# Masked cross-attention followed by a mixture-of-experts feed-forward block

A Trainium2 kernel in raw Bass, and a series of changes to it. Each change is traced through the code, then its result is given.

The kernel takes 32 batch entries as 16 pairs in four groups of four, and each body but the first and the last runs attention for one group beside the feed-forward of the group before it. PE does all matmuls and transposes into eight PSUM banks, ACT copies, exponentiates and applies relu, DVE masks, normalises and splits, Pool takes powers, low halves and expert sums, and SP moves data. Each feed-forward has 36 up units (nine experts of four), and `step(g, n)` issues up unit n and down unit n - LAG; PLAN spreads the 39 steps over four quarters in three runs each. Hidden values pass through `Hh` and `Hl`, rings of HR = 4 slots, and the expert outputs alternate between `YB[0]` and `YB[1]`, the latter also serving as `MB` for transposes and projections. Semaphores that count by pair, unit or group order the engines.

## The inputs

The reference program's inputs, by name, type and shape:

~~~text
x: float32 [32, 56, 128]
ctx_1024: float32 [32, 1500, 128]
mask_Bx1xS2_ik1: int32 [32, 1, 1500]
L0_xattn_Wq: float32 [128, 128]
L0_xattn_bq: float32 [128]
L0_xattn_Wk: float32 [128, 128]
L0_xattn_bk: float32 [128]
L0_xattn_Wv: float32 [128, 128]
L0_xattn_bv: float32 [128]
L0_xattn_Wo: float32 [128, 128]
L0_xattn_bo: float32 [128]
L0_xattn_g0: float32 [128]
L0_xattn_beta0: float32 [128]
L0_ffn_norm_weight: float32 [128]
L0_ffn_router_w: float32 [8, 128]
L0_ffn_sw1: float32 [128, 512]
L0_ffn_sb1: float32 [512]
L0_ffn_sw2: float32 [512, 128]
L0_ffn_sb2: float32 [128]
L0_ffn_ew1: float32 [8, 128, 512]
L0_ffn_eb1: float32 [8, 512]
L0_ffn_ew2: float32 [8, 512, 128]
L0_ffn_eb2: float32 [8, 128]
~~~

## The kernel

This version passes the check below. Parts that the changes do not touch are left out, as marked.

~~~python
import concourse.bass as bass
from concourse import mybir
from contextlib import ExitStack
F32 = mybir.dt.float32
F32R = mybir.dt.float32r
BF16 = mybir.dt.bfloat16
I32 = mybir.dt.int32
ALU = mybir.AluOpType
ACT = mybir.ActivationFunctionType
AX = mybir.AxisListType
P = 128
B, SQ, D = 32, 56, 128
SK = 1500
HID = 512
NE = 8
NX = NE + 1
HALF = 64
PAIRS = B // 2
GP = 4
GROUPS = PAIRS // GP
GT = GP * 2 * SQ
PT2 = 2 * SQ
KC = (SK + P - 1) // P
KF = KC - 1
KT = SK - KF * P
SC = 3
SN = SK // SC
MC = HID // P
UNITS = NX * MC
LAG = 3
STEPS = UNITS + LAG
HR = 4
SCALE = 1.0 / float(D) ** 0.5
MASKED = -1.0e30
LN_EPS = 1e-5
RMS_EPS = 1e-8
PLAN = [(0, 2, 4), (5, 3, 3), (5, 3, 3), (5, 4, 2)]
assert sum(map(sum, PLAN)) == STEPS
FROM = [sum(map(sum, PLAN[:q])) for q in range(GP)]
POOL_LO = [0, 1, 3]
DVE_HI = [2, 4] + [FROM[q] + PLAN[q][0] + i for q in range(1, GP) for i in range(1, 4) if FROM[q] + PLAN[q][0] + i < UNITS]
def build(nc, x, ctx_in, ctxT_in, mask, mats_d, cols_d, rows_d, sw1, sw2, sb2, ew1, ew2, eb2, out):
    es = ExitStack()
    with es:
        def sb(name, shape, dt=F32):
            return es.enter_context(nc.sbuf_tensor(name, shape, dt))
        def ps(name, shape, dt=F32):
            return es.enter_context(nc.psum_tensor(name, shape, dt))
        def sem(name):
            return es.enter_context(nc.semaphore(name))
        mbias_d = nc.dram_tensor("mbias_scratch", [B, SK], BF16, kind="Internal").ap()
        comb_d = nc.dram_tensor("comb_scratch", [GROUPS, NE * GT], F32, kind="Internal").ap()
        mats = sb("mats_sb", [P, 5 * P])
        WqT_s, WkT_s, WvT_s, Wo_s, ident = (mats[:, i * P:(i + 1) * P] for i in range(5))
        rows = sb("rows_sb", [P, 3 * D])
        bo_bc, g0_bc, beta_bc = (rows[:, i * D:(i + 1) * D] for i in range(3))
        X = sb("X_sb", [P, PAIRS, D])
        ctxT = sb("ctxT_sb", [P, 2, 2, SK])
        ctxN = sb("ctxN_sb", [P, 2, 2, KC, D])
        mb = sb("mb_sb", [P, 2, SK], BF16)
        S = sb("S_sb", [P, SK])
        PT = sb("PT_sb", [P, KC, P])
        wh = sb("wh_sb", [P, NX, 2 * HID], F32R)
        wl = sb("wl_sb", [P, NX, 2 * HID], F32R)
        comb_bc = sb("comb_bc_sb", [P, NE * GT])
        qT = sb("qT_sb", [P, GP * P])
        xn0 = sb("xn0_sb", [P, GP, D])
        xn0T = sb("xn0T_sb", [P, GP * P])
        y_last = xn0T[:, :].rearrange("p (c h) -> p c h", h=HALF)
        xn = sb("xn_sb", [P, GP, D])
        xT = sb("xT_sb", [P, GT])
        xh = sb("xh_sb", [P, GT], F32R)
        xl = sb("xl_sb", [P, GT], F32R)
        Hf = sb("Hf_sb", [P, 2, GT])
        Hh = sb("Hh_sb", [P, HR, GT], F32R)
        Hl = sb("Hl_sb", [P, HR, GT], F32R)
        acc = sb("acc_sb", [P, GP, 2, HALF])
        tmp = sb("tmp_sb", [P, 2, GT])
        o1 = sb("o1_sb", [P, D])
        o1T = sb("o1T_sb", [P, P])
        a1f = sb("a1f_sb", [P, 4 * D], BF16)
        a1 = a1f[:, 0:2 * D].bitcast(F32)
        a2 = a1f[:, 2 * D:4 * D].bitcast(F32)
# ... lines 84 to 88 left out
        prod = sb("prod_sb", [P, 3])
        cols = sb("cols_sb", [P, 4 + NE + UNITS])
        bq_c, bk_c, bv_c, nw_c = (cols[:, i:i + 1] for i in range(4))
        rwT = cols[:, 4:4 + NE]
        b1 = cols[:, 4 + NE:4 + NE + UNITS]
        b2 = sb("b2_sb", [NE + 1, D])
        combT = sb("combT_sb", [NE + 1, GP * 2, HALF])
        combJ = sb("combJ_sb", [NE * GP, PT2])
        mi = S[:, 0:B * SK // P].bitcast(I32)
# ... lines 98 to 130 left out
        SB_ = [ps(f"S{c}_ps", [P, 512]) for c in range(SC)]
        UB = [ps(f"U{c}_ps", [P, 512]) for c in range(2)]
        YB = [ps(f"Y{c}_ps", [P, 512]) for c in range(2)]
        MB = YB[1]
        OM = ps("O_ps", [P, 512])
        OB, AB, RB = OM[:, 0:D], OM[:, D:2 * D], OM[:, 2 * D:3 * D]
# ... lines 137 to 205 left out
        downed = sem("downed")
        y_read = sem("y_read")
        acc_added = sem("acc_added")
        out_made = sem("out_made")
        out_sent = sem("out_sent")
        dve_step = sem("dve_step")
        def run_bodies(eng, body):
            body("first", 0)
            with eng.Fori(1, GROUPS - 1) as g:
                body("mid", g)
            body("late", GROUPS - 1)
            body("last", GROUPS)
        def has(kind, what):
            if what == "attn":
                return kind != "last"
            if what == "ffn":
                return kind != "first"
            if what == "next_q":
                return kind in ("first", "mid")
        def hi_by_dve(n):
            return n in DVE_HI
        def lo_by_pool(n):
            return n in POOL_LO
        def hi_made(f, n):
            mine = [i for i in range(UNITS) if hi_by_dve(i)]
            return h_hi, f * len(mine) + mine.index(n) + 1
        def lo_made(f, n):
            before = sum(i <= n for i in POOL_LO)
            if lo_by_pool(n):
                return h_split_pool, f * len(POOL_LO) + before
            return h_split, f * (UNITS - len(POOL_LO)) + n + 1 - before
        def weighed_at(n):
            e, late = (n - LAG + 1) // MC - 1, (n - LAG + 1) % MC
            return e if e >= 1 and late == (2 if e == 1 else 0) else 0
        def raw_weights(e):
            return comb_bc[:, (e % 3) * 2 * HID:(e % 3 + 1) * 2 * HID]
        def thirds(q):
            k = {1: 0, 2: 1, GP: 2}.get(q)
            return [] if k is None else list(range(k * NX // 3, (k + 1) * NX // 3))
        def steps_of(q):
            n, out_ = sum(map(sum, PLAN[:q])), []
            for a in PLAN[q]:
                out_.append(list(range(n, n + a)))
                n += a
            return out_
        block = es.enter_context(nc.Block())
        def pair_in(sem_list, g, q, per, ahead=0):
            q += ahead
            return sem_list[q % 2], per * (g * (GP // 2) + q // 2 + 1)
        @block.sync
        def _(sp):
# ... lines 257 to 265 left out
            def load_x(g0, g1):
                sp.wait_ge(x_cleared, 2)
                for b in range(2):
                    sp.dma_start(X[b * HALF:b * HALF + SQ, g0 * GP:g1 * GP, :], xv[b][:, g0 * GP:g1 * GP, :])\
                        .then_inc(x1_in if g0 == 1 else x_rest_in, 16)
            def load_T(p, slot):
                sp.dma_start(ctxT[:, slot, :, :], ctxT_in[bass.ds(p * 2, 2), :, :].rearrange("b d k -> d b k"))\
                    .then_inc(ctxT_here[slot], 16)
            def load_mb(p, slot):
                for b in range(2):
                    sp.dma_start(mb[b * HALF:(b + 1) * HALF, slot, :],
                                 mbias_d[bass.ds(p * 2 + b, 1), :].broadcast_to([HALF, SK]))\
                        .then_inc(mb_here[slot], 16)
            def load_N(p, slot):
                src = ctx_in[bass.ds(p * 2, 2), :, :]
                sp.dma_start(ctxN[:, slot, :, 0:KF, :],
                             src[:, 0:KF * P, :].rearrange("b (k c) d -> k b c d", c=KF)).then_inc(ctxN_here[slot], 16)
                sp.dma_start(ctxN[0:KT, slot, :, KF, :],
                             src[:, KF * P:SK, :].rearrange("b k d -> k b d")).then_inc(ctxN_here[slot], 16)
# ... lines 285 to 302 left out
            def body(kind, g):
                for q in range(GP):
                    p = g * GP + q
                    more = has(kind, "attn") and not (kind == "late" and q >= 2)
                    if q == 1 and has(kind, "ffn"):
                        f = g - 1
                        sp.wait_ge(combJ_made, g)
                        sp.dma_start(comb_d[bass.ds(f, 1), :].rearrange("o (r t) -> (o r) t", t=PT2), combJ[:, :])\
                            .then_inc(comb_out, 16)
                        if kind == "mid":
                            sp.wait_ge(w_split, NX)
                        sp.wait_ge(comb_out, g * 16)
                        for part, here in ((slice(0, 2 * GT), comb_here), (slice(2 * GT, NE * GT), comb_rest_here)):
                            sp.dma_start(comb_bc[:, part], comb_d[bass.ds(f, 1), part]
                                         .broadcast_to([P, part.stop - part.start])).then_inc(here, 16)
                        sp.dma_start(combT[0:NE, :, 0:SQ], comb_d[bass.ds(f, 1), :]
                                     .rearrange("o (e c i) -> (o e) c i", e=NE, i=SQ)).then_inc(combT_here, 16)
                    if more:
                        sp.wait_ge(scored, (p + 1) * SC)
                        load_T(p + 2, q % 2)
                        sp.wait_ge(masked, (p + 1) * SC)
                        load_mb(p + 2, q % 2)
                    if kind == "first" and q == 0:
                        load_x(1, 2)
                    if kind == "first" and q < 3:
                        load_weights(q)
                    if kind == "first" and q == GP - 1:
                        sp.wait_ge(pv_done, p)
                        load_N(p + 1, (q + 1) % 2)
                    if more and not (kind == "first" and q == GP - 2):
                        sp.wait_ge(pv_done, p + 1)
                        load_N(p + 2, q % 2)
                if kind == "first":
                    load_x(2, GROUPS)
                    sp.wait_ge(combT_clear, 1)
                    sp.dma_start(b2[0:NE, :], eb2).then_inc(b2_here, 16)
                    sp.dma_start(b2[NE:NE + 1, :], sb2.rearrange("(o d) -> o d", o=1)).then_inc(b2_here, 16)
                if has(kind, "ffn"):
                    f = g - 1
                    sp.wait_ge(out_made, g + 1)
                    for b in range(2):
                        sp.dma_start(ov[b][:, bass.ds(f * GP, GP), :],
                                     X[b * HALF:b * HALF + SQ, bass.ds(f * GP, GP), :]).then_inc(out_sent, 16)
            run_bodies(sp, body)
            sp.wait_ge(out_sent, GROUPS * 32)
        def has_before(kind, q):
            return q > 0 and has(kind, "attn")
        def pair_of(t, p):
            return t[:, bass.ds(p, 1), :].rearrange("p o d -> p (o d)")
        @block.gpsimd
        def _(pool):
# ... lines 354 to 360 left out
            def next_rstd(at):
                pool.wait_ge(x0_stat, at)
                pool.tensor_tensor(rs0[:, :], ve0[:, :], mneg[:, :], ALU.pow).then_inc(x0_rstd, 1)
            def next_x(g, at, pairs=range(GP)):
                pool.wait_ge(x0_norm, at)
                pool.wait_ge(rows_in, 16)
                for j in pairs:
                    xj = pair_of(X, g * GP + j)
                    pool.tensor_tensor(xj, xj, beta_bc[:, :], ALU.add).then_inc(xb_made, 1)
            next_rstd(1)
            next_x(0, 1)
            def split_lo(e):
                pool.wait_ge(w_hi, e + 1)
                pool.tensor_tensor(wl[:, e, :], raw_weights(e), wh[:, e, :].bitcast(F32), ALU.subtract)\
                    .then_inc(w_split, 1)
            def rstd1(g, q):
                p1 = g * GP + q
                pool.wait_ge(a_stat, p1)
                pool.tensor_tensor(rs1[:, :], ve1[:, :], mneg[:, 0:1], ALU.pow).then_inc(a_rstd, 1)
            def rstd2(g, q):
                p1 = g * GP + q
                pool.wait_ge(x1_stat, p1)
                pool.tensor_tensor(rs2[:, :], ve2[:, :], mneg[:, 0:1], ALU.pow).then_inc(x1_rstd, 1)
            def add_expert(g, e):
                f = g - 1
                pool.wait_ge(y_read, f * NX + e + 1)
                if e > 1:
                    pool.wait_ge(acc_added, f * (NE - 1) + e - 1)
                a = acc[:, :, :, 0:SQ].rearrange("p j b i -> p (j b) i")
                pool.tensor_tensor(a, a, tmp[:, e % 2, :].rearrange("p (c i) -> p c i", i=SQ), ALU.add)\
                    .then_inc(acc_added, 1)
            def body(kind, g):
                for q in range(GP):
                    if has_before(kind, q):
                        rstd1(g, q)
                        if kind == "first" and q == 2:
                            next_x(g + 1, g + 2)
                        if kind == "first":
                            for e in thirds(q)[0:2]:
                                split_lo(e)
                        if kind == "first" and q == 1:
                            next_rstd(g + 2)
                        rstd2(g, q)
                        if kind == "first":
                            for e in thirds(q)[2:3]:
                                split_lo(e)
                    if q == 2 and kind == "mid":
                        next_rstd(g + 2)
                    if has(kind, "ffn"):
                        for i, n in enumerate(sum(steps_of(q), [])):
                            if kind == "mid" and q == GP - 1 and i < GP:
                                next_x(g + 1, g + 2, [i])
                            if lo_by_pool(n):
                                pool.wait_ge(relued, (g - 1) * UNITS + n + 1)
                                if hi_by_dve(n):
                                    pool.wait_ge(*hi_made(g - 1, n))
                                pool.tensor_tensor(Hl[:, n % HR, :], Hf[:, n % 2, :], Hh[:, n % HR, :].bitcast(F32),
                                                   ALU.subtract).then_inc(h_split_pool, 1)
                            if 1 <= weighed_at(n) < NE:
                                add_expert(g, weighed_at(n))
                if has(kind, "attn"):
                    rstd1(g, GP)
                    rstd2(g, GP)
                if kind == "first":
                    for e in thirds(GP):
                        split_lo(e)
            run_bodies(pool, body)
        @block.tensor
        def _(pe):
            mm, tr = pe.matmul, pe.transpose
            pe.wait_ge(mats_in, 32)
            pe.wait_ge(dve_init, 3)
            mm(SB_[0][:, 0:D], WqT_s, WkT_s, start=True, stop=True).then_inc(setup_mm, 1)
            mm(UB[0][:, 0:1], WkT_s, bq_c, start=True, stop=True)
            mm(UB[0][:, 1:2], WqT_s, bk_c, start=True, stop=True)
            mm(UB[0][:, 2:3], bq_rep, bk_c, start=True, stop=True).then_inc(setup_mm, 1)
            mm(SB_[1][:, 0:D], WvT_s, Wo_s, start=True, stop=True).then_inc(setup_mm, 1)
            mm(SB_[2][:, 0:D], bv_rep, Wo_s, start=True, stop=True).then_inc(setup_mm, 1)
            def next_q(g1):
                pe.wait_ge(x0_norm, g1)
                if not isinstance(g1, int) or g1 > 2:
                    pe.wait_ge(y_read, (g1 - 3) * NX + 6)
                for j in range(GP):
                    last = tr(MB[:, j * P:(j + 1) * P], xn0[:, j, :], ident)
                last.then_inc(xn0_turned, 1)
            def next_q2(g1):
                pe.wait_ge(xn0T_made, g1)
                mm(MB[:, :], Wqk[:, :], xn0T[:, :], start=True, stop=True).then_inc(q_projected, 1)
            def next_c(g1):
                for j in range(GP):
                    last = mm(RB[:, j:j + 1], xn0T[:, j * P:(j + 1) * P], prod[:, 1:2], start=True, stop=True)
                last.then_inc(c_projected, 1)
            def scores(kind, g, q, ahead):
                qn = (q + ahead) % GP
# ... lines 455 to 458 left out
                for c in range(SC):
                    if ahead:
                        pe.wait_ge(p_copied, (p - 1) * SC + c + 1)
                    for b in range(2):
                        last = mm(SB_[c][b * HALF:(b + 1) * HALF, 0:SN],
                                  qT[:, qn * P + b * HALF:qn * P + (b + 1) * HALF],
                                  ctxT[:, qn % 2, b, c * SN:(c + 1) * SN], start=True, stop=True)
                    last.then_inc(scored, 1)
            next_q(1)
            pe.wait_ge(setup_ev, 4)
            next_q2(1)
            next_c(1)
            scores("first", 0, 0, 0)
            def turn_p(g, q):
                p = g * GP + q
                pe.wait_ge(exped, (p + 1) * SC)
                for c in range(SC):
                    for i in range(4):
                        k = c * 4 + i
                        if k < KF:
                            last = tr(SB_[c][:, i * P:(i + 1) * P], S[:, k:KF * P:KF], ident)
                        else:
                            last = tr(SB_[c][0:KT, i * P:(i + 1) * P], S[:, KF * P:SK], ident)
                    last.then_inc(p_turned, 1)
            def route(g):
                pe.wait_ge(xT_made, g)
                for j in range(GP):
                    last = mm(MB[0:PT2, j * NE:(j + 1) * NE], xT[:, j * PT2:(j + 1) * PT2], rwT,
                              start=True, stop=True)
                last.then_inc(routed, 1)
            def step(g, n):
                f = g - 1
                if n < UNITS:
                    e, m = n // MC, n % MC
                    if n == 0:
                        pe.wait_ge(x_split, g)
                    if m == 0:
                        pe.wait_ge(w_split, e + 1)
                    if n >= 2:
                        pe.wait_ge(relued, f * UNITS + n - 1)
                    u = UB[n % 2][:, 0:GT]
                    w1 = slice(m * P, (m + 1) * P)
                    mm(u, wh[:, e, w1], xh[:, :], start=True, stop=False)
                    mm(u, wh[:, e, w1], xl[:, :], start=False, stop=False)
                    mm(u, wl[:, e, w1], xh[:, :], start=False, stop=True).then_inc(upped, 1)
                u = n - LAG
                if u >= 0:
                    e, m, r = u // MC, u % MC, u % HR
                    if m == 0 and e == 1:
                        pe.wait_ge(combJ_made, g)
                    if m == 0 and e > 1:
                        pe.wait_ge(y_read, f * NX + e - 1)
                    pe.wait_ge(*lo_made(f, u))
                    y = YB[e % 2][:, 0:GT]
                    w2 = slice(HID + m * D, HID + (m + 1) * D)
                    mm(y, wh[:, e, w2], Hh[:, r, :], start=(m == 0), stop=False)
                    mm(y, wh[:, e, w2], Hl[:, r, :], start=False, stop=False)
                    i = mm(y, wl[:, e, w2], Hh[:, r, :], start=False, stop=(m == MC - 1))
                    i.then_inc(downed, 1)
            def pv(kind, g, q):
                p, slot = g * GP + q, q % 2
                pe.wait_ge(*pair_in(ctxN_here, g, q, 32))
                if not (kind == "first" and q == 0):
                    pe.wait_ge(a1_made, p)
                if q == GP - 1 and has(kind, "next_q"):
                    pe.wait_ge(cq_made, g + 2)
                for k in range(KC):
                    if k == 8 and q == 0 and has(kind, "ffn"):
                        route(g)
                    if k == 10 and q == 0 and has(kind, "ffn"):
                        step(g, 0)
                    if k % 4 == 0:
                        pe.wait_ge(p_copied, p * SC + k // 4 + 1)
                    n = P if k < KF else KT
                    for b in range(2):
                        last = mm(OM[b * HALF:(b + 1) * HALF, 0:D], PT[0:n, k, b * HALF:(b + 1) * HALF],
                                  ctxN[0:n, slot, b, k, :], start=(k == 0), stop=(k == KC - 1))
                last.then_inc(pv_done, 1)
            def turn_o(kind, g, q):
                p1 = g * GP + q + 1
                pe.wait_ge(o1_made, p1)
                tr(AB, o1[:, :], ident).then_inc(o1_turned, 1)
            def proj(g, q):
                pe.wait_ge(o1T_made, g * GP + q + 1)
                mm(AB, o1T[:, :], Wvo[:, :], start=True, stop=True).then_inc(projected, 1)
            def turn_x(g):
                pe.wait_ge(xn_made, g * GP)
                pe.wait_ge(out_made, g)
                for j in range(GP):
                    last = tr(MB[:, j * P:(j + 1) * P], xn[:, j, :], ident)
                last.then_inc(xn_turned, 1)
            def turn_comb(g):
                pe.wait_ge(comb_made, g)
                tr(MB[0:NE * GP, 0:PT2], comb[:, :, :].rearrange("p e j -> p (e j)"), ident[0:PT2, 0:PT2])\
                    .then_inc(comb_turned, 1)
            def turn_y(g):
                pe.wait_ge(combT_here, g * 16)
                pe.wait_ge(b2_here, 32)
                pe.wait_ge(acc_added, g * (NE - 1))
                for j in range(GP):
                    y = MB[:, j * P:(j + 1) * P]
                    mm(y, combT[:, 2 * j:2 * j + 2, :].rearrange("e b i -> e (b i)"), b2[:, :],
                       start=(j == 0), stop=False)
                    mm(y, acc[:, j, :, :].rearrange("p b i -> p (b i)"), ident, start=False, stop=False)
                pe.wait_ge(y_read, g * NX)
                for j in range(GP):
                    last = mm(MB[:, j * P:(j + 1) * P], xn0T[:, j * P:(j + 1) * P], ident,
                              start=False, stop=(j == GP - 1))
                last.then_inc(y_turned, 1)
            def body(kind, g):
                attn, ffn = has(kind, "attn"), has(kind, "ffn")
                for q in range(GP):
                    sa, sb1, sb2_ = steps_of(q) if ffn else ([], [], [])
                    next_q_here = q == GP - 1 and has(kind, "next_q") and kind != "first"
                    if attn:
                        turn_p(g, q)
                    if next_q_here:
                        next_q(g + 2)
                    for i, n in enumerate(sa):
                        if i == 1 and next_q_here:
                            next_q2(g + 2)
                            pe.wait_ge(a1_made, g * GP + q)
                            next_c(g + 2)
                        if i == 3 and next_q_here:
                            pe.wait_ge(q_made, g + 2)
                        step(g, n)
                    if kind == "first" and q == GP - 1:
                        pe.wait_ge(a1_made, g * GP + q)
                        next_c(g + 2)
                    if attn and (q < GP - 1 or has(kind, "next_q")):
                        scores(kind, g, q, 1)
                    if q == 0 and ffn:
                        turn_x(g)
                    if attn:
                        pv(kind, g, q)
                    if q == 0 and ffn and not attn:
                        route(g)
                    for n in sb1:
                        if not (n == 0 and attn):
                            step(g, n)
                    if kind == "first" and q == GP - 2:
                        next_q(g + 2)
                    if attn:
                        turn_o(kind, g, q)
                    if kind == "first" and q == GP - 2:
                        next_q2(g + 2)
                    for i, n in enumerate(sb2_):
                        if q == GP - 1 and attn and i == len(sb2_) - 1:
                            proj(g, q)
                        step(g, n)
                    if q == 0 and ffn:
                        turn_comb(g)
                    if attn and not (q == GP - 1 and sb2_):
                        proj(g, q)
                if ffn:
                    turn_y(g)
            run_bodies(pe, body)
        @block.scalar
        def _(act):
            A = nc.scalar.activation
            def copy(dst, src):
                return A(dst, src, ACT.Copy)
            act.wait_ge(setup_mm, 1)
            copy(Wqk[:, :], SB_[0][:, 0:D]).then_inc(setup_ev, 1)
            act.wait_ge(setup_mm, 2)
            copy(prod[:, :], UB[0][:, 0:3]).then_inc(setup_ev, 1)
            act.wait_ge(setup_mm, 3)
            copy(Wvo[:, :], SB_[1][:, 0:D]).then_inc(setup_ev, 1)
            act.wait_ge(setup_mm, 4)
            copy(bv_wo, SB_[2][:, 0:D]).then_inc(setup_ev, 1)
            def take_q(g1):
                act.wait_ge(xn0_turned, g1)
                copy(xn0T[:, :], MB[:, :]).then_inc(xn0T_made, 1)
            def take_q2(g1):
                act.wait_ge(q_projected, g1)
                A(qT[:, :], MB[:, :], ACT.Identity, bias=prod[:, 0:1]).then_inc(q_made, 1)
            act.wait_ge(setup_ev, 4)
            take_q(1)
            take_q2(1)
            def split_hi(e):
                act.wait_ge(w_here[e % 3], 32 * (e // 3 + 1))
                copy(wh[:, e, :], raw_weights(e)).then_inc(w_hi, 1)
            def exp_chunk(p, c):
                if c == 0:
                    act.wait_ge(shifted, p + 1)
                    if not (isinstance(p, int) and p == 0):
                        act.wait_ge(rsum_read, p)
                s = S[:, c * SN:(c + 1) * SN]
                A(s, s, ACT.Exp, bias=nbias[:, 0:1], scale=SCALE, accum_out=rsum[:, c:c + 1]).then_inc(exped, 1)
            def copy_p(kind, g, q, c):
                p = g * GP + q
                act.wait_ge(p_turned, p * SC + c + 1)
                if not (kind == "first" and q == 0):
                    act.wait_ge(pv_done, p)
                if c < SC - 1:
                    copy(PT[:, c * 4:(c + 1) * 4, :].rearrange("p k t -> p (k t)"), SB_[c][:, :]).then_inc(p_copied, 1)
                else:
                    copy(PT[:, c * 4:KF, :].rearrange("p k t -> p (k t)"), SB_[c][:, 0:(KF - c * 4) * P])
                    copy(PT[0:KT, KF, :], SB_[c][0:KT, (KF - c * 4) * P:(KC - c * 4) * P]).then_inc(p_copied, 1)
            def take_o(g, q):
                act.wait_ge(o1_turned, g * GP + q + 1)
                copy(o1T[:, :], AB).then_inc(o1T_made, 1)
            def take_x(g):
                act.wait_ge(xn_turned, g)
                A(xT[:, :].rearrange("p (c i) -> p c i", i=SQ),
                  MB[:, :].rearrange("p (c h) -> p c h", h=HALF)[:, :, 0:SQ], ACT.Copy, scale=nw_c)\
                    .then_inc(xT_made, 1)
                act.wait_ge(xT_made, g)
                copy(xh[:, :], xT[:, :]).then_inc(x_hi, 1)
            def take_logits(g):
                act.wait_ge(routed, g)
                A(el[:, :, :].rearrange("p j e -> p (j e)"), MB[0:PT2, 0:GP * NE], ACT.Exp, scale=-1.0).then_inc(el_made, 1)
            def relu(g, n):
                f, r = g - 1, n % HR
                if n < UNITS:
                    act.wait_ge(upped, f * UNITS + n + 1)
                    if n >= 2:
                        act.wait_ge(*lo_made(f, n - 2))
                    if n >= HR:
                        act.wait_ge(downed, f * UNITS + n - HR + 1)
                    u = UB[n % 2][:, 0:GT]
                    if not hi_by_dve(n):
                        A(Hh[:, r, :], u, ACT.Relu, bias=b1[:, n:n + 1])
                    A(Hf[:, n % 2, :], u, ACT.Relu, bias=b1[:, n:n + 1]).then_inc(relued, 1)
                if n - LAG == MC - 1:
                    act.wait_ge(downed, f * UNITS + MC)
                    copy(acc[:, :, :, 0:SQ].rearrange("p j b i -> p (j b) i"),
                         YB[0][:, 0:GT].rearrange("p (c i) -> p c i", i=SQ)).then_inc(y_read, 1)
            for c in range(SC):
                exp_chunk(0, c)
            def body(kind, g):
                attn, ffn = has(kind, "attn"), has(kind, "ffn")
                for q in range(GP):
                    sa, sb1, sb2_ = steps_of(q) if ffn else ([], [], [])
                    next_q_here = q == GP - 1 and has(kind, "next_q") and kind != "first"
                    chunks = list(range(SC)) if attn and (q < GP - 1 or has(kind, "next_q")) else []
                    if attn:
                        for c in range(SC):
                            copy_p(kind, g, q, c)
                    if next_q_here:
                        take_q(g + 2)
                    for i, n in enumerate(sa):
                        if i == 1 and next_q_here:
                            take_q2(g + 2)
                        relu(g, n)
                    if kind == "first" and q < 3:
                        for e in thirds(q):
                            split_hi(e)
                    if ffn and q == 0:
                        take_x(g)
                        take_logits(g)
                    for i, n in enumerate(sb1):
                        relu(g, n)
                        if i >= 1 and chunks:
                            exp_chunk(g * GP + q + 1, chunks.pop(0))
                    if not ffn:
                        for c in chunks:
                            exp_chunk(g * GP + q + 1, c)
                        chunks = []
                    if kind == "first" and q == GP - 2:
                        take_q(g + 2)
                    if attn:
                        take_o(g, q)
                    if kind == "first" and q == GP - 2:
                        take_q2(g + 2)
                    if kind == "first" and q == GP - 1:
                        for e in thirds(GP):
                            split_hi(e)
                    for n in sb2_:
                        relu(g, n)
                        if chunks:
                            exp_chunk(g * GP + q + 1, chunks.pop(0))
            run_bodies(act, body)
        @block.vector
        def _(dve):
            V = nc.vector
            made, before = [0], [0]
            stood = [0]
            def stand(sem, value):
                dve.wait_ge(sem, value)
                if not isinstance(value, int):
                    V.memset(scrap[:, stood[0]:stood[0] + 1], 0.0)
                    stood[0] += 1
            def own(ins, wait=dve.wait_ge):
                ins.then_inc(dve_step, 1)
                made[0] += 1
                wait(dve_step, before[0] + made[0])
            dve.wait_ge(mask_in, 16)
            V.tensor_scalar(mf, mi, 0.0, MASKED, ALU.is_equal, ALU.mult).then_inc(mbias_made, 1)
            V.memset(zero_pp, 0.0).then_inc(dve_init, 1)
            V.memset(acc[:, :, :, :], 0.0).then_inc(out_made, 1)
            V.memset(combT[:, :, :], 1.0).then_inc(combT_clear, 1)
            dve.wait_ge(mats_in, 32)
            dve.wait_ge(dve_init, 1)
            V.tensor_scalar(bv_rep, zero_pp, bv_c, None, ALU.add).then_inc(dve_init, 1)
            V.tensor_scalar(bq_rep, zero_pp, bq_c, None, ALU.add).then_inc(dve_init, 1)
            def x0_stats(g):
                for j in range(GP):
                    i = V.bn_stats(st0[:, j, :], pair_of(X, g * GP + j))
                own(i, wait=stand)
                for j in range(GP):
                    i = V.bn_aggr(mv0[:, j, :], st0[:, j, :])
                own(i)
                V.tensor_scalar(ve0[:, :], mv0[:, :, 1], LN_EPS, None, ALU.add).then_inc(x0_stat, 1)
            def x0_normalise(g):
                dve.wait_ge(x0_rstd, g + 1)
                for j in range(GP):
                    i = V.tensor_scalar(xn0[:, j, :], pair_of(X, g * GP + j), mv0[:, j, 0:1], rs0[:, j:j + 1],
                                        ALU.subtract, ALU.mult)
                i.then_inc(x0_norm, 1)
            def take_c(g1):
                dve.wait_ge(c_projected, g1)
                V.tensor_scalar(cq[:, :], RB[:, 0:GP], prod[:, 2:3], None, ALU.add).then_inc(cq_made, 1)
# ... lines 772 to 793 left out
            def sum_rows(g, q):
                dve.wait_ge(exped, (g * GP + q + 1) * SC)
                V.tensor_reduce(rtot[:, :], rsum[:, :], AX.X, ALU.add).then_inc(rsum_read, 1)
                dve.wait_ge(rsum_read, g * GP + q + 1)
                own(V.reciprocal(rinv[:, :], rtot[:, :]))
            def make_o1(g, q):
                dve.wait_ge(pv_done, g * GP + q + 1)
                V.tensor_scalar(o1[:, :], OB, rinv[:, 0:1], None, ALU.mult).then_inc(o1_made, 1)
# ... lines 802 to 821 left out
            def tail3(g, q):
                p1 = g * GP + q
                dve.wait_ge(x1_rstd, p1)
                V.tensor_scalar(xn[:, (q - 1) % GP, :], pair_of(X, p1 - 1), mv2[:, 0:1], rs2[:, 0:1],
                                ALU.subtract, ALU.mult).then_inc(xn_made, 1)
            def split_x(g):
                dve.wait_ge(x_hi, g)
                V.tensor_tensor(xl[:, :], xT[:, :], xh[:, :].bitcast(F32), ALU.subtract).then_inc(x_split, 1)
# ... lines 830 to 839 left out
            def combine2(g):
                dve.wait_ge(pool_init, 3)
                lower = low[:, :, :].rearrange("p (o e) j -> p o e j", o=1).broadcast_to([PT2, GP, NE, NE])
                own(V.tensor_tensor(cmpe, cmpe, lower, ALU.mult))
                own(V.tensor_tensor(cmpg, cmpg, cmpe, ALU.add))
                own(V.tensor_reduce(rank, cmpg, AX.X, ALU.add))
# ... lines 846 to 854 left out
            def take_comb(g):
                dve.wait_ge(comb_turned, g)
                V.tensor_copy(combJ[:, :], MB[0:GP * NE, 0:PT2]).then_inc(combJ_made, 1)
            def split_h(g, n):
                f, r = g - 1, n % HR
                if n < UNITS and (hi_by_dve(n) or not lo_by_pool(n)):
                    dve.wait_ge(relued, f * UNITS + n + 1)
                    if hi_by_dve(n):
                        V.tensor_copy(Hh[:, r, :], Hf[:, n % 2, :]).then_inc(h_hi, 1)
                    if not lo_by_pool(n):
                        if hi_by_dve(n):
                            dve.wait_ge(*hi_made(f, n))
# ... lines 867 to 869 left out
                if e:
# ... lines 871 to 874 left out
                    if 3 <= e < NE:
                        dve.wait_ge(acc_added, f * (NE - 1) + e - 2)
                    dve.wait_ge(downed, f * UNITS + (e + 1) * MC)
                    w = comb_bc[:, (e - 1) * GT:e * GT]
                    if e < NE:
                        V.tensor_tensor(tmp[:, e % 2, :], YB[e % 2][:, 0:GT], w, ALU.mult).then_inc(y_read, 1)
                    else:
                        V.tensor_tensor(y_last[:, :, 0:SQ], YB[e % 2][:, 0:GT].rearrange("p (c i) -> p c i", i=SQ),
                                        w.rearrange("p (c i) -> p c i", i=SQ), ALU.mult).then_inc(y_read, 1)
            def finish(g):
                dve.wait_ge(y_turned, g)
                xg = X[:, bass.ds((g - 1) * GP, GP), :].rearrange("p j d -> p (j d)")
                V.tensor_tensor(xg, MB[:, :], xg, ALU.add).then_inc(out_made, 1)
            take_c(1)
            for c in range(SC):
# ... lines 890 to 895 left out
            def body(kind, g):
                attn, ffn = has(kind, "attn"), has(kind, "ffn")
                for q in range(GP):
                    sa, sb1, sb2_ = steps_of(q) if ffn else ([], [], [])
                    scores_here = attn and (q < GP - 1 or has(kind, "next_q"))
                    back = []
                    if has_before(kind, q):
                        back = [lambda: tail1(g, q), lambda: tail2(g, q), lambda: tail3(g, q)]
                    if attn:
                        sum_rows(g, q)
                    if back:
                        back.pop(0)()
                    if kind == "first" and q == 2:
                        x0_normalise(g + 1)
                    for i, n in enumerate(sa):
                        split_h(g, n)
                        if back:
                            back.pop(0)()
                        if i == 1 and q == GP - 1 and has(kind, "next_q"):
                            take_c(g + 2)
                    while ffn and back:
                        back.pop(0)()
                    if not sa and q == GP - 1 and has(kind, "next_q"):
                        take_c(g + 2)
                    if scores_here:
                        for c in range(SC):
                            mask_chunk(g, q, 1, c)
                        shift(g, q, 1)
                    if q == 0 and ffn:
                        split_x(g)
                    if attn:
                        make_o1(g, q)
                    if kind == "first" and q == 1:
                        dve.wait_ge(x1_in, 32)
                        x0_stats(g + 1)
                    for d in back:
                        d()
                    for i, n in enumerate(sb1 + sb2_):
                        if q == 0 and i < 3:
                            (combine1, combine2, combine3)[i](g)
                        split_h(g, n)
                        if q == 1 and i == 3 and has(kind, "next_q"):
                            dve.wait_ge(x_rest_in, 32)
                            x0_stats(g + 1)
                        if q == 2 and i == 1 and has(kind, "next_q"):
                            x0_normalise(g + 1)
                    if q == 0 and ffn:
                        take_comb(g)
                if attn:
                    tail1(g, GP)
                    tail2(g, GP)
                if ffn:
                    finish(g)
                if attn:
                    tail3(g, GP)
# ... lines 951 to 959 left out
OWN_MID = 44
_INS = ['x', 'ctx_1024', 'ctxT', 'mask_Bx1xS2_ik1', 'mats', 'cols', 'rows', 'L0_ffn_sw1', 'L0_ffn_sw2',
        'L0_ffn_sb2', 'L0_ffn_ew1', 'L0_ffn_ew2', 'L0_ffn_eb2']
def kernel(**inputs):
# ... lines 964 to 976 left out
    for name in _INS:
        v = np.ascontiguousarray(a[name])
        arrays[f"in_{name}_dram"] = v
        args.append(nc.dram_tensor(f"in_{name}_dram", v.shape, mybir.dt.from_np(v.dtype), kind="ExternalInput").ap())
    out = nc.dram_tensor("out_dram", (B, SQ, D), F32, kind="ExternalOutput").ap()
# ... lines 982 to 985 left out
~~~

## The check

Each version is built for the chip and then run in the instruction-level simulator with its race detector on. The run must end, and the outputs must be finite and agree with the reference within bounds. A version can fail by a data race (a PSUM bank conflict among them), a semaphore race, a deadlock, NaN or inf, wrong values, a read of memory that it has not written, or a refusal by the build. The simulator fills memory that was never written with NaN and refuses most reads of bytes that still belong to an earlier tile.

## Change 1, to the kernel above

~~~diff
--- before.py
+++ after.py
@@ -34,11 +34,13 @@
 MASKED = -1.0e30
 LN_EPS = 1e-5
 RMS_EPS = 1e-8
-PLAN = [(0, 2, 4), (5, 3, 3), (5, 3, 3), (5, 4, 2)]
+PLAN = [(0, 2, 4), (4, 4, 3), (4, 4, 3), (5, 4, 2)]
 assert sum(map(sum, PLAN)) == STEPS
 FROM = [sum(map(sum, PLAN[:q])) for q in range(GP)]
+EXP_AFTER = [1, 1, 1, 1]
+HI0 = [2, 4]
 POOL_LO = [0, 1, 3]
-DVE_HI = [2, 4] + [FROM[q] + PLAN[q][0] + i for q in range(1, GP) for i in range(1, 4) if FROM[q] + PLAN[q][0] + i < UNITS]
+DVE_HI = HI0 + [FROM[q] + PLAN[q][0] + i for q in range(1, GP) for i in range(1, 4) if FROM[q] + PLAN[q][0] + i < UNITS]
 def build(nc, x, ctx_in, ctxT_in, mask, mats_d, cols_d, rows_d, sw1, sw2, sb2, ew1, ew2, eb2, out):
     es = ExitStack()
     with es:
@@ -709,7 +711,7 @@
                         take_logits(g)
                     for i, n in enumerate(sb1):
                         relu(g, n)
-                        if i >= 1 and chunks:
+                        if i >= EXP_AFTER[q] and chunks:
                             exp_chunk(g * GP + q + 1, chunks.pop(0))
                     if not ffn:
                         for c in chunks:
@@ -724,9 +726,9 @@
                     if kind == "first" and q == GP - 1:
                         for e in thirds(GP):
                             split_hi(e)
-                    for n in sb2_:
+                    for i, n in enumerate(sb2_, len(sb1)):
                         relu(g, n)
-                        if chunks:
+                        if i >= EXP_AFTER[q] and chunks:
                             exp_chunk(g * GP + q + 1, chunks.pop(0))
             run_bodies(act, body)
         @block.vector
~~~

The change moves one step from the first to the second run in the middle quarters of PLAN, which recomputes DVE_HI, and gates exp_chunk by EXP_AFTER. Two things are to be checked: whether each unit of the new DVE_HI has its Hh slot written by exactly one engine and counted by hi_made, and whether the exp_chunk calls now ahead of take_o wait on nothing that needs take_o.

DVE_HI evaluates to [2, 4, 11, 12, 13, 22, 23, 24, 34, 35], because FROM stays [0, 6, 17, 28]. For these units ACT skips its `Hh` write under `if not hi_by_dve(n):`, and split_h makes the only one, `V.tensor_copy(Hh[:, r, :], Hf[:, n % 2, :]).then_inc(h_hi, 1)`. That is ten increments per group in rising n, which is what `f * len(mine) + mine.index(n) + 1` counts. For n >= HR, relu waits on `downed` for unit n - 4 before raising `relued`, and split_h waits on `relued`, so the slot is free.

Quarters 1 and 2 now have sb1 = 10..13 and 21..24, so i = 1, 2, 3 issue all three chunks before take_o. Only chunk 0 waits: on `shifted, p + 1` and `rsum_read, p`. DVE raises `rsum_read` in sum_rows at the head of the quarter and calls shift before make_o1. The printed waiter for take_o's `o1T_made` is proj, which PE issues after every sb1 step. The relus between them need steps that PE issues ahead of turn_o. No wait circles back to take_o.

Verdict: it passes the check.

Result: the version passed the check.

## Change 2, on top of change 1

~~~diff
--- before.py
+++ after.py
@@ -34,10 +34,10 @@
 MASKED = -1.0e30
 LN_EPS = 1e-5
 RMS_EPS = 1e-8
-PLAN = [(0, 2, 4), (4, 4, 3), (4, 4, 3), (5, 4, 2)]
+PLAN = [(0, 2, 4), (5, 3, 3), (5, 3, 3), (5, 4, 2)]
 assert sum(map(sum, PLAN)) == STEPS
 FROM = [sum(map(sum, PLAN[:q])) for q in range(GP)]
-EXP_AFTER = [1, 1, 1, 1]
+EXP_AFTER = [1,0,0,0]
 HI0 = [2, 4]
 POOL_LO = [0, 1, 3]
 DVE_HI = HI0 + [FROM[q] + PLAN[q][0] + i for q in range(1, GP) for i in range(1, 4) if FROM[q] + PLAN[q][0] + i < UNITS]
~~~

The change restores five-step first runs in the middle quarters of PLAN and lets exp_chunk follow the first sb1 step in every quarter but 0. Two things are to be checked: whether shifted and rsum_read for the next pair can be reached before ACT goes on to take_o, and whether hi_made and lo_made count correctly for the DVE_HI that the new PLAN yields.

In quarters 1 to 3 sb1 is 11..13, 22..24 and 33..36, so chunk 0 of the next pair follows the first relu there. That relu waits on `upped` from a step that PE issues after scores and pv. By the Trainium skill, "TensorE: Matmul & The Clock Gate", matmuls complete in program order, so the next pair's `scored` counts are in. DVE runs sum_rows first, which raises `rsum_read` to g * GP + q + 1, the count chunk 0 needs. It then takes the sa units, already relued, and calls mask_chunk and shift before make_o1. The tails called there belong to the previous pair, `p1 = g * GP + q`, whose take_o ACT issued a quarter earlier. Both counts arrive without this quarter's take_o.

DVE_HI is [2, 4, 12, 13, 14, 23, 24, 25, 34, 35]. These ten are copied by split_h in rising n, one `h_hi` each, matching hi_made's f * 10 plus position. POOL_LO is [0, 1, 3], leaving 33 units to `h_split`; unit 12 asks for f * 33 + 10, and units 2 and 4..12 are ten. Both counts agree with their producers.

Verdict: it passes the check.

Result: the version passed the check.

## Change 3, on top of change 2

~~~diff
--- before.py
+++ after.py
@@ -692,7 +692,7 @@
                 attn, ffn = has(kind, "attn"), has(kind, "ffn")
                 for q in range(GP):
                     sa, sb1, sb2_ = steps_of(q) if ffn else ([], [], [])
-                    next_q_here = q == GP - 1 and has(kind, "next_q") and kind != "first"
+                    next_q_here = q == GP - 1 and has(kind, "next_q")
                     chunks = list(range(SC)) if attn and (q < GP - 1 or has(kind, "next_q")) else []
                     if attn:
                         for c in range(SC):
@@ -703,6 +703,8 @@
                         if i == 1 and next_q_here:
                             take_q2(g + 2)
                         relu(g, n)
+                    if next_q_here and not sa:
+                        take_q2(g + 2)
                     if kind == "first" and q < 3:
                         for e in thirds(q):
                             split_hi(e)
@@ -711,7 +713,7 @@
                         take_logits(g)
                     for i, n in enumerate(sb1):
                         relu(g, n)
-                        if i >= EXP_AFTER[q] and chunks:
+                        if i >= 1 and chunks:
                             exp_chunk(g * GP + q + 1, chunks.pop(0))
                     if not ffn:
                         for c in chunks:
~~~

The change lets next_q_here hold on ACT in the first body, adds take_q2 there when sa is empty, and fixes the sb1 exp_chunk threshold at 1. Two things are to be checked: whether all three exp_chunk calls are still issued per pair across sb1 and sb2_, and whether each take_q and take_q2 matches one next_q or next_q2 and reads that result from MB.

sb1 has 2, 3, 3 and 4 steps, so `i >= 1` issues one, two, two and three chunks there. In sb2_ the index starts at `len(sb1)`, at least 2, which passes EXP_AFTER, so the remaining two, one, one and zero chunks follow. All three are issued per pair.

In the first body PE calls next_q(2) and next_q2(2) once, under `if kind == "first" and q == GP - 2:`; its own next_q_here keeps `kind != "first"`. ACT keeps its calls at q = 2 and now repeats take_q(2) and take_q2(2) at q = 3. The repeated take_q waits for `xn0_turned` at 2, long reached, and copies `MB` into `xn0T`, although next_q2 has since overwritten `MB`.

At q = 3 PE issues turn_p, then next_c(2), whose four matmuls read `xn0T`. The furthest PE count that ACT has awaited there is `p_turned`, through copy_p, and take_q waits on nothing from next_c. The write to `xn0T` therefore races those reads. The extra `xn0T_made` and `q_made` increments would also release the mid body's waits early, but that body runs later.

Verdict: it fails with a data race.

Result: the version failed with a data race.

~~~text
RaceCondition: Single-core race (core 0)
WRITE(xn0T_sb) without proper synchronization with prior op READ(xn0T_sb) which is PE instruction #171, but this WRITE is only synchronized with PE instructions through #170.
Prior Instruction I-850 :  PE Matmult wait:S[a1_made]>=3 out=[dt.float32@O_ps_set+256:[[512, 128], [1, 1]]] in=[dt.float32@prod_sb_set+1:[[3, 128], [1, 1]], dt.float32@xn0T_sb_set:[[512, 128], [1, 128]]] start_tensor_calc=True stop_tensor_calc=True tile_size=(128, 128) tile_position=(0, 0) 
Current Instruction I-2687 : ACT Activation wait:S[xn0_turned]>=2 out=[dt.float32@xn0T_sb_set:[[512, 128], [1, 512]]] in=[dt.float32@Y1_ps_set:[[512, 128], [1, 512]], 0, 1, 0] func=ActivationFunctionType.Copy  update:S[xn0T_made]++1
~~~
